# A change to a kernel

A Trainium2 kernel in Tile. Each change is traced through the code before it is run; then its result is given, and at the end why.

## The inputs

From the reference program:

~~~python
kernel_name = 'mk_flamingo_gated_d1_seqx_r2_ee6b0b'
~~~

The reference program's inputs, by name, type and shape:

~~~text
x: float32 [32, 100, 512]
ctx_1024: float32 [32, 722, 512]
mask_BxS2_bk1: bool [32, 722]
g_xattn: float32 [1]
g_ffn: float32 [1]
L0_xattn_W: float32 [512, 512]
L0_xattn_final_v: float32 [1, 512]
L0_ffn_clip_x: float32 [1]
L0_ffn_clip_down: float32 [1]
L0_ffn_w_gate: float32 [1408, 512]
L0_ffn_w_up: float32 [1408, 512]
L0_ffn_w_down: float32 [512, 1408]
~~~

## The kernel

This version passes the check below.

~~~python
import math
from contextlib import ExitStack
from functools import partial
import concourse.bass as bass
import concourse.tile as tile
from concourse import mybir
from concourse.masks import make_identity
from concourse._compat import with_exitstack
F32 = mybir.dt.float32
F32R = mybir.dt.float32r
BF16 = mybir.dt.bfloat16
I32 = mybir.dt.int32
U8 = mybir.dt.uint8
AF = mybir.ActivationFunctionType
ALU = mybir.AluOpType
AX = mybir.AxisListType
PSUM = bass.MemoryType.PSUM
P = 128
B, S, D = 32, 100, 512
S2 = 722
NL = 4
FF = 1408
NFC = D // P
NIC = FF // P
GB = 4
NG = B // GB
NP = B // 2
TB = GB * S
NT = B * S
NTT = NT // P
LN_EPS = 1e-5
QMAX = 127.0
MAGIC = 12582912.0
MASKED = -1e30
def _plan():
    order = [r for g in range(NG) for r in (g, B // 2 - 1 - g, B // 2 + g, B - 1 - g)]
    caps = []
    for r in order:
        u = (B - r) / (B + 1)
        c = S2 // 4 * (u + 0.75 * math.sqrt(u * (1.0 - u) / (B + 2))) + 1.0
        caps.append(min(S2 // 4, 2 * math.ceil(c / 2)))
    return order, caps
ORDER, CAPS = _plan()
NKG = [sum(CAPS[g * GB : (g + 1) * GB]) for g in range(NG)]
KMAX = max(CAPS)
NX = 16
def first_key(i):
    return sum(CAPS[i // GB * GB : i])
class Common:
    def __init__(self, nc, **kw):
        self.nc = nc
        self.__dict__.update(kw)
    def ln_stats(self, pool, src, mv, b):
        nc = self.nc
        st = pool.tile([S, nc.vector.BN_STATS_DIM], F32, tag="bnst", name=f"bnst{b}")
        nc.vector.bn_stats(st, src)
        nc.vector.bn_aggr(mv[:, b, :], st)
    def ln_rstd(self, mv, rstd, b0, n):
        nc, sl = self.nc, slice(b0, b0 + n)
        nc.gpsimd.tensor_scalar(rstd[:, sl], mv[:, sl, 1], LN_EPS, 1.0, ALU.add, ALU.mult)
        nc.gpsimd.tensor_tensor(rstd[:, sl], rstd[:, sl], self.nhalf[:, :n], ALU.pow)
    def ln_apply(self, dst, src, mv, rstd, b):
        self.nc.vector.tensor_scalar(dst, src, mv[:, b, 0:1], rstd[:, b : b + 1], ALU.subtract, ALU.mult)
    def weight_tile(self, pool, ps, src, row0, width, scale_col, dst):
        nc = self.nc
        pieces = [(c, min(D, width - c)) for c in range(0, width, D)]
        name = f"{dst.name}_{row0}"
        ws, wqs, inv = {}, {}, {}
        def load(k):
            c, n = pieces[k]
            ws[k] = pool.tile([P, n], F32, tag="wnat", bufs=4, name=f"wn_{name}_{c}")
            nc.sync.dma_start(out=ws[k], in_=src[row0 : row0 + P, c : c + n])
        def scale():
            big = pool.tile([P, len(pieces)], F32, tag="wbig", name=f"wb_{name}")
            for k in range(len(pieces)):
                nc.vector.tensor_reduce(big[:, k : k + 1], ws[k], AX.X, ALU.max, apply_absolute_value=True)
            if len(pieces) > 1:
                nc.vector.tensor_reduce(big[:, 0:1], big, AX.X, ALU.max)
            nc.vector.tensor_scalar_mul(scale_col, big[:, 0:1], 1.0 / QMAX)
            inv[0] = pool.tile([P, 1], F32, tag="winv", name=f"wi_{name}")
            nc.vector.reciprocal(inv[0], scale_col)
        def quantise(k):
            c, n = pieces[k]
            w = ws.pop(k)
            wqs[k] = pool.tile([P, n], BF16, tag="wq", bufs=4, name=f"wq_{name}_{c}")
            nc.gpsimd.tensor_scalar(w, w, inv[0], MAGIC, ALU.mult, ALU.add)
            nc.gpsimd.tensor_scalar(wqs[k], w, -MAGIC, 1.0, ALU.add, ALU.mult)
        def transpose(k):
            c0, m = pieces[k][0] // P, pieces[k][1] // P
            wq = wqs.pop(k)
            tp = ps.tile([P, m, P], BF16, tag="misc", name=f"wtp_{name}_{c0}")
            for c in range(m):
                nc.tensor.transpose(tp[:, c, :], wq[:, c * P : (c + 1) * P], self.identb)
            nc.scalar.copy(dst[:, c0 : c0 + m, row0 : row0 + P], tp)
        return load, scale, [(partial(quantise, k), partial(transpose, k)) for k in range(len(pieces))]
    def x2_prep(self, pool, ps, xn, i):
        nc = self.nc
        tp = ps.tile([P, NFC, S], F32, tag="misc", name=f"x2tp{i}")
        for c in range(NFC):
            nc.tensor.transpose(tp[:, c, :], xn[:, c * P : (c + 1) * P], self.ident[:S, :S])
        t = pool.tile([P, NFC * S], F32, tag="xs2", name=f"xs2_{i}")
        tp = tp.rearrange("p c s -> p (c s)")
        nc.scalar.copy(t, tp)
        nc.vector.tensor_reduce(self.amax[:, i : i + 1], tp, AX.X, ALU.max, apply_absolute_value=True)
        return lambda: nc.sync.dma_start(out=self.xn2_dram[bass.ds(self.batch(i), 1)].rearrange("o p n -> p (o n)"), in_=t)
    def weight_work(self):
        c = self
        work = [(c.w_gate, i * P, D, c.sg[:, i : i + 1], c.wgT) for i in range(NIC)]
        work += [(c.w_up, i * P, D, c.su[:, i : i + 1], c.wuT) for i in range(NIC)]
        work += [(c.w_down, i * P, FF, c.sd[:, i : i + 1], c.wdT) for i in range(NFC)]
        return work
def general_attention(tc, cm):
    nc = tc.nc
    KC = (S2 + P - 1) // P
    KLAST = S2 - (KC - 1) * P
    NFULL = (KC - 1) * P
    HALVES = ((0, 362), (362, 360))
    with ExitStack() as es:
        p2 = es.enter_context(tc.tile_pool(name="gp2", bufs=2))
        ps_k = es.enter_context(tc.tile_pool(name="gps_k", bufs=2, space=PSUM))
        ps_1 = es.enter_context(tc.tile_pool(name="gps_1", bufs=1, space=PSUM))
        wT = p2.tile([P, NFC, D], F32, name="wT", bufs=1)
        nc.sync.dma_start(out=wT, in_=cm.w_t.rearrange("(c p) h -> p c h", p=P))
        ctxT, vnat, msk, qT, kT, prob, pv, sums = ({} for _ in range(8))
        xr = cm.xr
        def load_x(g):
            for i in range(g * GB, (g + 1) * GB):
                cm.load_x(i)
        def load_ctx(b):
            v = cm.batch(b)
            c = p2.tile([P, S2 * NFC], F32, tag="ctxT", name=f"gctxT{b}")
            nc.sync.dma_start(out=c, in_=cm.ctx_t[bass.ds(v, 1)].rearrange("o p n -> p (o n)"))
            m = p2.tile([S, S2], U8, tag="mask", name=f"gmask{b}")
            nc.sync.dma_start(out=m, in_=cm.mask[bass.ds(v, 1), :].to_broadcast([S, S2]))
            t = p2.tile([P, KC, D], F32, tag="vnat", name=f"gvnat{b}")
            nc.sync.dma_start(out=t[:, : KC - 1, :],
                              in_=cm.ctx_nat[bass.ds(v, 1), :NFULL, :].rearrange("o (c p) d -> p (o c) d", p=P))
            nc.sync.dma_start(out=t[:KLAST, KC - 1, :],
                              in_=cm.ctx_nat[bass.ds(v, 1), NFULL:, :].rearrange("o p d -> p (o d)"))
            ctxT[b], msk[b], vnat[b] = c.rearrange("p (k c e) -> p k c e", c=NFC, e=2), m, t
        def ln1(g):
            for j in range(GB):
                cm.ln_stats(p2, xr[g * GB + j], cm.mv1, g * GB + j)
            cm.ln_rstd(cm.mv1, cm.rstd1, g * GB, GB)
        def ln2(g):
            cm.ln_rstd(cm.mv2, cm.rstd2, g * GB, GB)
            for j in range(GB):
                b = g * GB + j
                cm.ln_apply(xr[b], xr[b], cm.mv2, cm.rstd2, b)
                cm.x2_prep(p2, ps_1, xr[b], b)()
        def q_pair(pr):
            xnT = p2.tile([P, NFC, 2 * S], F32, tag="xnT", name=f"gxnT{pr}", bufs=1)
            for j in range(2):
                b = 2 * pr + j
                xn = p2.tile([S, D], F32, tag="xn", name=f"gxn{b}")
                cm.ln_apply(xn, xr[b], cm.mv1, cm.rstd1, b)
                tp = ps_1.tile([P, NFC, S], F32, tag="misc", name=f"gxtp{b}")
                for c in range(NFC):
                    nc.tensor.transpose(tp[:, c, :], xn[:, c * P : (c + 1) * P], cm.ident[:S, :S])
                nc.scalar.copy(xnT[:, :, j * S : (j + 1) * S], tp)
            q = p2.tile([P, NL, 2 * S], F32, tag="qT", name=f"gqT{pr}")
            for lp in range(NL // 2):
                qp = ps_1.tile([P, 2, 2 * S], F32, tag="misc", name=f"gqp{pr}_{lp}")
                for k in range(2):
                    l = 2 * lp + k
                    for c in range(NFC):
                        nc.tensor.matmul(qp[:, k, :], wT[:, c, l * P : (l + 1) * P], xnT[:, c, :],
                                         start=(c == 0), stop=(c == NFC - 1))
                for k in range(2):
                    l = 2 * lp + k
                    nc.vector.tensor_scalar(q[:, l, :], qp[:, k, :], 0.0, cm.fv[:, l : l + 1], ALU.max, ALU.mult)
            qT[pr] = q
        def k_proj(b, l):
            k = p2.tile([P, S2], F32, tag="kT", name=f"gkT{b}_{l}", bufs=3)
            for k0, n in HALVES:
                kp = ps_k.tile([P, n], F32, tag="kp", name=f"gkp{b}_{l}_{k0}")
                for c in range(NFC):
                    nc.tensor.matmul(kp, wT[:, c, l * P : (l + 1) * P],
                                     ctxT[b][:, k0 // 2 : (k0 + n) // 2, c, :],
                                     start=(c == 0), stop=(c == NFC - 1))
                if k0 == 0:
                    nc.scalar.activation(k[:, :n], kp, AF.Relu)
                else:
                    nc.vector.tensor_scalar_max(k[:, k0:], kp, 0.0)
            kT[b, l] = k
        def scores(b, l):
            k, pr = kT.pop((b, l)), b // 2
            sp = ps_1.tile([S, 2, 512], F32, tag="sc", name=f"gsc{b}_{l}")
            e = p2.tile([S, S2], F32, tag="prob", name=f"gprob{b}_{l}", bufs=3)
            for a, (k0, n) in enumerate(HALVES):
                nc.tensor.matmul(sp[:, a, :n], qT[pr][:, l, (b % 2) * S : (b % 2 + 1) * S], k[:, k0 : k0 + n],
                                 start=True, stop=True)
            for a, (k0, n) in enumerate(HALVES):
                nc.vector.scalar_tensor_tensor(e[:, k0 : k0 + n], msk[b][:, k0 : k0 + n], MASKED, sp[:, a, :n],
                                               ALU.mult, ALU.add)
            nmax = p2.tile([S, 1], F32, tag="nmax", name=f"gnmax{b}_{l}")
            nc.vector.tensor_reduce(nmax, e, AX.X, ALU.max, negate=True)
            if l == 0:
                sums[b] = p2.tile([S, NL], F32, tag="sums", name=f"gsums{b}")
            nc.scalar.activation(e, e, AF.Exp, bias=nmax, accum_out=sums[b][:, l : l + 1])
            prob[b, l] = e
        def prob_t(b, l):
            e = prob.pop((b, l))
            tp = ps_1.tile([P, 2, 512], F32, tag="pT", name=f"gpT{b}_{l}")
            eT = p2.tile([P, KC, S], F32, tag="eT", name=f"geT{b}_{l}")
            for c in range(KC - 1):
                nc.tensor.transpose(tp[:, 0, c * S : (c + 1) * S], e[:, c * P : (c + 1) * P], cm.ident[:S, :S])
            nc.tensor.transpose(tp[:KLAST, 1, :S], e[:, (KC - 1) * P :], cm.ident[:S, :S])
            nc.vector.tensor_copy(eT[:, : KC - 1, :].rearrange("p c s -> p (c s)"), tp[:, 0, : (KC - 1) * S])
            nc.scalar.copy(eT[:KLAST, KC - 1, :], tp[:KLAST, 1, :S])
            return eT
        def attend(b, l, eT):
            if l == 0:
                pv[b] = ps_1.tile([S, D], F32, tag="pv", name=f"gpv{b}")
            cols = slice(l * P, (l + 1) * P)
            for c in range(KC):
                kc = P if c < KC - 1 else KLAST
                nc.tensor.matmul(pv[b][:, cols], eT[:kc, c, :], vnat[b][:kc, c, cols],
                                 start=(c == 0), stop=(c == KC - 1))
            if l == NL - 1:
                r = p2.tile([S, NL], F32, tag="r", name=f"gr{b}")
                nc.vector.reciprocal(r, sums.pop(b))
                nc.vector.tensor_scalar_mul(r, r, cm.tanh_x[:S])
                for ll in range(NL):
                    cols = slice(ll * P, (ll + 1) * P)
                    nc.vector.scalar_tensor_tensor(xr[b][:, cols], pv[b][:, cols], r[:, ll : ll + 1], xr[b][:, cols],
                                                   ALU.mult, ALU.add)
                nc.sync.dma_start(out=cm.x2_dram[bass.ds(cm.batch(b), 1)].rearrange("o s d -> s (o d)"), in_=xr[b])
                cm.ln_stats(p2, xr[b], cm.mv2, b)
        weights = cm.weight_work()
        load_ctx(0)
        load_x(1)
        load_ctx(1)
        ln1(0)
        ln1(1)
        steps = [(b, l) for b in range(B) for l in range(NL)]
        n = len(steps)
        for i in range(n + 2):
            if i < n:
                b, l = steps[i]
                k_proj(b, l)
                if i == 0:
                    q_pair(0)
            eT = prob_t(*steps[i - 2]) if i >= 2 else None
            if 1 <= i <= n:
                scores(*steps[i - 1])
            if i >= 2:
                pb, pl = steps[i - 2]
                attend(pb, pl, eT)
                if pl == NL - 1:
                    if pb + 2 < B:
                        load_ctx(pb + 2)
                    if pb % GB == GB - 1:
                        g = pb // GB
                        ln2(g)
                        if g + 2 < NG:
                            load_x(g + 2)
                            ln1(g + 2)
            if i < n:
                if b % 2 == 1 and l == 1 and b // 2 + 1 < B // 2:
                    q_pair(b // 2 + 1)
                elif weights and b >= 2:
                    load, scale, parts = cm.weight_tile(p2, ps_1, *weights.pop(0))
                    for k in range(len(parts)):
                        load(k)
                    scale()
                    for part in parts:
                        for step in part:
                            step()
        assert not weights
def short_attention(tc, cm):
    nc = tc.nc
    with ExitStack() as es:
        p2 = es.enter_context(tc.tile_pool(name="w2", bufs=2))
        ps = es.enter_context(tc.tile_pool(name="wps", bufs=2, space=PSUM))
        nmask = p2.tile([B, KMAX], BF16, name="nmask", bufs=1)
        cH, cL, xn1, xT, qT, kT, val, prob, xn2, store, bias = ({} for _ in range(11))
        xr = cm.xr
        def load_ctx(g):
            for i in range(g * GB, (g + 1) * GB):
                cm.load_ctx(i)
        def load_v(i):
            v, val[i] = cm.batch(i), []
            for c in range(chunks(i)):
                t = p2.tile([P, D], F32, tag="v", name=f"v{i}_{c}", bufs=11)
                k0 = S2 - (chunks(i) - c) * P
                nc.sync.dma_start(out=t, in_=cm.ctx_nat[bass.ds(v, 1), k0 : k0 + P, :].rearrange("o p d -> p (o d)"))
                val[i].append(t)
        def chunks(i):
            return (CAPS[i] + P - 1) // P
        def split_ctx(g, each=False):
            cH[g] = p2.tile([P, NFC, NKG[g]], F32R, tag="cH", name=f"cH{g}", bufs=1)
            cL[g] = p2.tile([P, NFC, NKG[g]], F32R, tag="cL", name=f"cL{g}", bufs=1)
            pieces = [(first_key(i), CAPS[i]) for i in range(g * GB, (g + 1) * GB)] if each else [(0, NKG[g])]
            for k0, n in pieces:
                r = cm.raw[:, k0 * NFC : (k0 + n) * NFC].rearrange("p (k c e) -> p c k e", c=NFC, e=2)
                H, L = (t[g][:, :, k0 : k0 + n].rearrange("p c (k e) -> p c k e", e=2) for t in (cH, cL))
                nc.scalar.copy(H, r)
                nc.vector.tensor_tensor(L, r, H.bitcast(F32), ALU.subtract)
        def normalise(dst, src, mv, rstd, i):
            nb = p2.tile([S, 1], F32, tag="nb", name=f"nb_{dst.name}", bufs=3)
            nc.vector.scalar_tensor_tensor(nb, mv[:, i, 0:1], -1.0, rstd[:, i : i + 1], ALU.mult, ALU.mult)
            nc.scalar.activation(dst, src, AF.Identity, bias=nb, scale=rstd[:, i : i + 1])
        def ln1(i, n):
            for k in range(i, i + n):
                cm.ln_stats(p2, xr[k], cm.mv1, k)
            cm.ln_rstd(cm.mv1, cm.rstd1, i, n)
        def x_apply(i):
            xn1[i] = p2.tile([S, D], F32, tag="xn", name=f"xn{i}")
            normalise(xn1[i], xr[i], cm.mv1, cm.rstd1, i)
        def x_prep(i):
            g, j = i // GB, i % GB
            if j == 0:
                xT[g] = tuple(p2.tile([P, NFC, TB], F32R, tag=f"xT{n}", name=f"xT{n}{g}", bufs=1) for n in "HL")
            xn = xn1.pop(i)
            tp = ps.tile([P, NFC, S], F32, tag="misc", name=f"xtp{i}")
            for c in range(NFC):
                nc.tensor.transpose(tp[:, c, :], xn[:, c * P : (c + 1) * P], cm.ident[:S, :S])
            H, L = (t[:, :, j * S : (j + 1) * S] for t in xT[g])
            nc.scalar.copy(H, tp)
            nc.vector.tensor_tensor(L, tp, H.bitcast(F32), ALU.subtract)
        def project(dst, l, H, L):
            cols = slice(l * P, (l + 1) * P)
            terms = [(w, t, c) for w, t in ((cm.wH, H), (cm.wL, H), (cm.wH, L)) for c in range(NFC)]
            for n, (w, t, c) in enumerate(terms):
                nc.tensor.matmul(dst, w[:, c, cols], t[:, c, :], start=(n == 0), stop=(n == len(terms) - 1))
        def q_proj(g, l):
            if l == 0:
                qT[g] = p2.tile([P, NL, TB], F32, tag="qT", name=f"qT{g}")
            qp = ps.tile([P, TB], F32, tag="kp", name=f"qp{g}_{l}")
            project(qp, l, *xT[g])
            nc.vector.tensor_scalar(qT[g][:, l, :], qp, 0.0, cm.fv[:, l : l + 1], ALU.max, ALU.mult)
        def k_proj(g, l):
            if l == 0:
                kT[g] = p2.tile([P, NL, NKG[g]], F32, tag="kT", name=f"kT{g}")
            kp = ps.tile([P, NKG[g]], F32, tag="kp", name=f"kp{g}_{l}")
            project(kp, l, cH[g], cL[g])
            nc.scalar.activation(kT[g][:, l, :], kp, AF.Relu)
        units = [(i, h0, NL // chunks(i)) for i in range(B) for h0 in range(0, NL, NL // chunks(i))]
        of_group = [[n for n, u in enumerate(units) if u[0] // GB == g] for g in range(NG)]
        def scores(n):
            i, h0, nh = units[n]
            g, j, c = i // GB, i % GB, CAPS[i]
            w, k0 = chunks(i) * P, first_key(i)
            sp = ps.tile([S, nh, w], F32, tag="sc", name=f"sc{n}")
            nc.tensor.matmul(sp[:, :, :c], cm.pick[:, i : i + 1].to_broadcast([B, S]),
                             nmask[:, KMAX - c :].rearrange("b (o k) -> b o k", o=1).to_broadcast([B, nh, c]),
                             start=True, stop=False)
            for h in range(nh):
                nc.tensor.matmul(sp[:, h, :c], qT[g][:, h0 + h, j * S : (j + 1) * S], kT[g][:, h0 + h, k0 : k0 + c],
                                 start=False, stop=(h == nh - 1))
            e = p2.tile([S, nh, w], F32, tag="e", name=f"e{n}", bufs=3)
            if c < w:
                nc.gpsimd.memset(e[:, :, : w - c], 0.0)
            nmax = p2.tile([S, nh], F32, tag="nmax", name=f"nmax{n}")
            nc.vector.tensor_reduce(nmax, sp[:, :, :c], AX.X, ALU.max, negate=True)
            sums = p2.tile([S, nh], F32, tag="sums", name=f"sums{n}", bufs=3)
            for h in range(nh):
                nc.scalar.activation(e[:, h, w - c :], sp[:, h, :c], AF.Exp, bias=nmax[:, h : h + 1],
                                     accum_out=sums[:, h : h + 1])
            prob[n] = e, sums
        def prob_t(n):
            e, sums = prob[n]
            e = e.rearrange("s h k -> s (h k)")
            tp = ps.tile([P, 4, S], F32, tag="pT", name=f"pT{n}", bufs=1)
            for c in range(4):
                nc.tensor.transpose(tp[:, c, :], e[:, c * P : (c + 1) * P], cm.ident[:S, :S])
            eT = p2.tile([P, 4, S], F32, tag="eT", name=f"eT{n}")
            nc.scalar.copy(eT, tp)
            r = p2.tile([S, units[n][2], 1], F32, tag="r", name=f"r{n}")
            nc.vector.reciprocal(r[:, :, 0], sums)
            nc.vector.tensor_scalar_mul(r, r, cm.tanh_x[:S])
            prob[n] = eT, r
        def attend(n):
            i, h0, nh = units[n]
            eT, r = prob.pop(n)
            m = chunks(i)
            pv = ps.tile([S, nh, P], F32, tag="pv", name=f"pv{n}", bufs=1)
            for h in range(nh):
                cols = slice((h0 + h) * P, (h0 + h + 1) * P)
                for c in range(m):
                    nc.tensor.matmul(pv[:, h, :], eT[:, h * m + c, :], val[i][c][:, cols],
                                     start=(c == 0), stop=(c == m - 1))
            t = p2.tile([S, nh, P], F32, tag="av", name=f"av{n}")
            nc.vector.tensor_tensor(t, pv, r.to_broadcast([S, nh, P]), ALU.mult)
            xs = xr[i][:, h0 * P : (h0 + nh) * P]
            nc.gpsimd.tensor_tensor(xs, xs, t.rearrange("s h d -> s (h d)"), ALU.add)
        def ln2(i):
            cm.ln_stats(p2, xr[i], cm.mv2, i)
            cm.ln_rstd(cm.mv2, cm.rstd2, i, 1)
        def x2_apply(i):
            xn2[i] = p2.tile([S, D], F32, tag="xn2", name=f"xn2_{i}")
            normalise(xn2[i], xr[i], cm.mv2, cm.rstd2, i)
        def x2_prep(i):
            store[i] = cm.x2_prep(p2, ps, xn2.pop(i), i)
        def store_x2(i):
            nc.sync.dma_start(out=cm.x2_dram[bass.ds(cm.batch(i), 1)].rearrange("o s d -> s (o d)"), in_=xr[i])
        def store_xn2(i):
            store.pop(i)()
        ev = []
        def at(time, fn, *a):
            ev.append((time, len(ev), fn, a))
        nc.vector.tensor_scalar_mul(nmask, cm.mrow[:, S2 - KMAX :], MASKED)
        at(-2.0, split_ctx, 0, True)
        for g in range(NG):
            t0 = 8.0 * g
            for l in range(NL):
                at(t0 + (4.5 if g == 0 else 0.5) + l, q_proj, g, l)
                at(t0 + (0.5 if g == 0 else 4.5) + l, k_proj, g, l)
            for j in range(GB):
                i = g * GB + j
                at(t0 + 3.2 + 1.6 * j, load_v, i)
                if g > 0:
                    at(t0 - 11.8 + 2 * j, cm.load_x, i)
                if j % 2 == 0:
                    at(t0 - 6.0 + 1.5 * j, ln1, i, 2)
                at(t0 - (1.2 if g == 1 else 5.0) + (0.3 if g == 1 else 1) * j, x_apply, i)
                at(t0 - (0.45 if g == 1 else 3.9) + (0.25 if g == 1 else 1) * j, x_prep, i)
            if g > 0:
                at(t0 + 0.1, split_ctx, g)
                at(t0 - 6.0, load_ctx, g)
            nu = len(of_group[g])
            for k, n in enumerate(of_group[g]):
                t = t0 + 8.05 + 8.0 * k / nu
                at(t, scores, n)
                at(t + 1.4, prob_t, n)
                at(t + 2.4, attend, n)
                if k + 1 == nu or units[of_group[g][k + 1]][0] != units[n][0]:
                    i = units[n][0]
                    at(t + 3.3, ln2, i)
                    at(t + 4.0, x2_apply, i)
                    at(t + 4.9, x2_prep, i)
                    at(t + 4.4, store_x2, i)
                    at(t + 5.6, store_xn2, i)
        work = cm.weight_work()
        pieces = sum((w[2] + D - 1) // D for w in work)
        t = 1.0
        for w in work:
            load, scale, steps = cm.weight_tile(p2, ps, *w)
            dt = 57.0 / pieces
            for k in range(len(steps)):
                at(t + k * dt, load, k)
            last = t + (len(steps) - 1) * dt
            at(last + 1.2, scale)
            for k, (quantise, transpose) in enumerate(steps):
                at(last + 1.6 + k * dt, quantise)
                at(last + 3.4 + k * dt, transpose)
            t += len(steps) * dt
        for _, _, fn, a in sorted(ev, key=lambda e: e[:2]):
            fn(*a)
@with_exitstack
def gated_xattn_ffn(ctx: ExitStack, tc: tile.TileContext, x, ctx_nat, ctx_t, mask, plan, g_xattn, g_ffn,
                    w_t, final_v, clip_x, clip_down, w_gate, w_up, w_down, out):
    nc = tc.nc
    const = ctx.enter_context(tc.tile_pool(name="const", bufs=1))
    dram = ctx.enter_context(tc.tile_pool(name="dram", bufs=1, space=bass.MemoryType.DRAM))
    x2_dram = dram.tile([B, S, D], F32, name="x2d", tag="x2d")
    xn2_dram = dram.tile([B, P, NFC * S], F32, name="xn2d", tag="xn2d")
    es_w = ExitStack()
    wgu = es_w.enter_context(tc.tile_pool(name="wgu", bufs=1, side="right"))
    wgT = wgu.tile([P, NFC, FF], BF16, name="wgT")
    wuT = wgu.tile([P, NFC, FF], BF16, name="wuT")
    wdT = const.tile([P, NIC, D], BF16, name="wdT")
    sg = const.tile([P, NIC], F32, name="sg")
    su = const.tile([P, NIC], F32, name="su")
    sd = const.tile([P, NFC], F32, name="sd")
    es_a = ExitStack()
    apool = es_a.enter_context(tc.tile_pool(name="att", bufs=1, side="right"))
    mrow = apool.tile([B, S2], U8, name="mrow")
    nc.sync.dma_start(out=mrow, in_=mask)
    pl = const.tile([B, 2 * B + 2], F32, name="plan")
    nc.scalar.dma_start(out=pl, in_=plan)
    place, caps, index, tie = pl[:, :B], pl[0:1, B : 2 * B], pl[:, 2 * B : 2 * B + 1], pl[:, 2 * B + 1 :]
    es_s = ExitStack()
    start = es_s.enter_context(tc.tile_pool(name="start", bufs=1))
    wT = start.tile([P, NFC, D], F32, name="wT")
    for l in range(NL):
        nc.scalar.dma_start(out=wT[:, :, l * P : (l + 1) * P],
                            in_=w_t[:, l * P : (l + 1) * P].rearrange("(c p) h -> p c h", p=P))
    back = start.tile([B, S2], F32, name="back")
    nc.gpsimd.iota(back, [[-1, S2]], base=S2, channel_multiplier=0, allow_small_or_imprecise_dtypes=True)
    ident = const.tile([P, P], F32, name="ident")
    make_identity(nc, ident)
    ones = const.tile([P, P], F32, name="ones")
    nc.vector.memset(ones, 1.0)
    keys = apool.tile([B, 1], F32, name="keys")
    nc.vector.scalar_tensor_tensor(back, mrow, 0.0, back, ALU.is_equal, ALU.mult)
    nc.vector.tensor_reduce(keys, back, AX.X, ALU.max)
    skey = apool.tile([B, 1], F32, name="skey")
    nc.vector.tensor_scalar(skey, keys, float(B), tie, ALU.mult, ALU.add)
    diag = apool.tile([B, B], F32, name="diag")
    nc.vector.tensor_scalar_mul(diag, ident[:B, :B], skey)
    perm = const.tile([1, B], I32, name="perm")
    fits = apool.tile([1, B], F32, name="fits")
    flag = apool.tile([1, 1], I32, name="flag")
    pick = apool.tile([B, B], BF16, name="pick")
    with tc.tile_pool(name="ps_0", bufs=1, space=PSUM) as ps_0:
        krow = ps_0.tile([B, B], F32, name="krow")
        nc.tensor.matmul(krow, ones[:B, :B], diag, start=True, stop=True)
        nc.vector.tensor_scalar(diag, krow, skey, None, ALU.is_gt)
        rank = apool.tile([B, 1], F32, name="rank")
        nc.vector.tensor_reduce(rank, diag, AX.X, ALU.add)
        nc.vector.tensor_scalar(diag, place, rank, None, ALU.is_equal)
        row = ps_0.tile([1, 2, B], F32, name="row")
        nc.tensor.matmul(row[:, 0, :], index, diag, start=True, stop=True)
        nc.tensor.matmul(row[:, 1, :], keys, diag, start=True, stop=True)
        nc.vector.tensor_copy(perm, row[:, 0, :])
        nc.vector.tensor_tensor(fits, row[:, 1, :], caps, ALU.is_le)
        nc.vector.scalar_tensor_tensor(fits, row[:, 1, :], 1.0, fits, ALU.is_ge, ALU.mult)
        nc.vector.tensor_reduce(flag, fits, AX.X, ALU.min)
    nc.vector.tensor_copy(pick, diag)
    regs = {}
    def batch(i):
        if i not in regs:
            regs[i] = nc.values_load(perm[0:1, i : i + 1], engines=[mybir.EngineType.SP], min_val=0, max_val=B - 1,
                                     skip_runtime_bounds_check_because="a batch's index, by its rank")
        return regs[i]
    raw_ctx = apool.tile([P, max(NKG) * NFC], F32, name="raw_ctx")
    xtiles = [apool.tile([S, D], F32, name=f"x{n}") for n in range(NX)]
    xr = {i: xtiles[i % NX] for i in range(B)}
    def load_ctx(i):
        k0, n = first_key(i) * NFC, CAPS[i] * NFC
        nc.sync.dma_start(out=raw_ctx[:, k0 : k0 + n],
                          in_=ctx_t[bass.ds(batch(i), 1), :, S2 * NFC - n :].rearrange("o p n -> p (o n)"))
    def load_x(i):
        nc.sync.dma_start(out=xr[i], in_=x[bass.ds(batch(i), 1)].rearrange("o p d -> p (o d)"))
    for i in range(GB):
        load_ctx(i)
    for i in range(GB):
        load_x(i)
    wH = apool.tile([P, NFC, D], F32R, name="wH")
    wL = apool.tile([P, NFC, D], F32R, name="wL")
    for l in range(NL):
        cols = slice(l * P, (l + 1) * P)
        nc.scalar.copy(wH[:, :, cols], wT[:, :, cols])
        nc.vector.tensor_tensor(wL[:, :, cols], wT[:, :, cols], wH[:, :, cols].bitcast(F32), ALU.subtract)
    es_s.close()
    identb = const.tile([P, P], BF16, name="identb")
    nc.vector.tensor_copy(identb, ident)
    nmagic = const.tile([P, 1], F32, name="nmagic")
    nc.gpsimd.memset(nmagic, -MAGIC)
    pmagic = const.tile([P, 1], F32, name="pmagic")
    nc.gpsimd.memset(pmagic, MAGIC)
    nhalf = const.tile([S, GB], F32, name="nhalf")
    nc.gpsimd.memset(nhalf, -0.5)
    amax = const.tile([P, B], F32, name="amax")
    raw = const.tile([P, 4], F32, name="raw")
    for j, src in enumerate((g_xattn, g_ffn, clip_x, clip_down)):
        nc.gpsimd.dma_start(out=raw[:, j : j + 1], in_=src.rearrange("(o n) -> o n", o=1).to_broadcast([P, 1]))
    act = const.tile([P, 4], F32, name="act")
    nc.scalar.activation(act[:, 2:4], raw[:, 2:4], AF.Sigmoid)
    nc.scalar.activation(act[:, 0:2], raw[:, 0:2], AF.Tanh)
    tanh_x, tanh_f, sig_x, sig_d = (act[:, j : j + 1] for j in range(4))
    fv = const.tile([P, NL], F32, name="fv")
    nc.gpsimd.dma_start(out=fv, in_=final_v)
    mv1 = apool.tile([S, B, 2], F32, name="mv1")
    rstd1 = apool.tile([S, B], F32, name="rstd1")
    mv2 = apool.tile([S, B, 2], F32, name="mv2")
    rstd2 = apool.tile([S, B], F32, name="rstd2")
    cm = Common(nc, ident=ident, identb=identb, nhalf=nhalf, amax=amax, tanh_x=tanh_x, fv=fv, xr=xr, w_t=w_t, wH=wH, wL=wL,
                mv1=mv1, rstd1=rstd1, mv2=mv2, rstd2=rstd2, x2_dram=x2_dram, xn2_dram=xn2_dram,
                w_gate=w_gate, w_up=w_up, w_down=w_down, wgT=wgT, wuT=wuT, wdT=wdT, sg=sg, su=su, sd=sd,
                batch=batch, load_x=load_x, load_ctx=load_ctx, raw=raw_ctx, ctx_nat=ctx_nat, ctx_t=ctx_t, mask=mask, mrow=mrow, pick=pick)
    ok = nc.values_load(flag[0:1, 0:1], min_val=0, max_val=1,
                        skip_runtime_bounds_check_because="the least of zeros and ones")
    first = dict(regs)
    with tc.If(ok == 1, preferred_fallthrough_block=True) as cond:
        short_attention(tc, cm)
    with cond.Else():
        regs.clear()
        regs.update(first)
        general_attention(tc, cm)
    es_a.close()
    small = ctx.enter_context(tc.tile_pool(name="small", bufs=1))
    def global_scale(pool, ps, parts, sig, name):
        mx = pool.tile([P, 1], F32, name=f"mx_{name}")
        nc.vector.tensor_reduce(mx, parts, AX.X, ALU.max)
        row = ps.tile([1, P], F32, name=f"row_{name}", tag="gs", bufs=1)
        nc.tensor.transpose(row, mx, ident)
        gm = pool.tile([1, 1], F32, name=f"gm_{name}")
        nc.vector.tensor_reduce(gm, row, AX.X, ALU.max)
        col = ps.tile([P, 1], F32, name=f"col_{name}", tag="gs", bufs=1)
        nc.tensor.matmul(col, ones[0:1, :], gm, start=True, stop=True)
        sc = pool.tile([P, 1], F32, name=f"sc_{name}")
        nc.vector.tensor_scalar(sc, col, sig, 1.0 / QMAX, ALU.mult, ALU.mult)
        inv = pool.tile([P, 1], F32, name=f"inv_{name}")
        nc.vector.reciprocal(inv, sc)
        return sc, inv
    hpool = ctx.enter_context(tc.tile_pool(name="h", bufs=1))
    h = hpool.tile([P, NIC, NT], F32, name="h")
    hmax = small.tile([P, NG * NIC], F32, name="hmax")
    with tc.tile_pool(name="ffn", bufs=2) as fp, tc.tile_pool(name="ps_f", bufs=3, space=PSUM) as ps_f:
        xs, xq = {}, {}
        def load(g):
            xs[g] = fp.tile([P, GB, NFC, S], F32, name=f"xs{g}", tag="xs")
            nc.sync.dma_start(out=xs[g], in_=xn2_dram[g * GB : (g + 1) * GB].rearrange("j p (c s) -> p j c s", c=NFC))
        def quantise_x(g, parts):
            xq[g] = fp.tile([P, GB, NFC, S], BF16, name=f"xq{g}", tag="xq")
            n = NFC // parts
            for c in range(0, NFC, n):
                t, q = xs[g][:, :, c : c + n, :], xq[g][:, :, c : c + n, :]
                nc.scalar.activation(t, t, AF.Identity, bias=pmagic, scale=sx_inv)
                nc.vector.tensor_scalar(t, t, MAGIC + QMAX, MAGIC - QMAX - 1.0, ALU.min, ALU.max)
                if parts > 1:
                    nc.vector.tensor_scalar(q, t, MAGIC, None, ALU.subtract)
                else:
                    nc.gpsimd.tensor_scalar(q, t, -MAGIC, 1.0, ALU.add, ALU.mult)
        load(0)
        load(1)
        sx, sx_inv = global_scale(small, ps_f, amax, sig_x, "x")
        sgx = small.tile([P, NIC], F32, name="sgx")
        sux = small.tile([P, NIC], F32, name="sux")
        quantise_x(0, NFC)
        nc.vector.tensor_scalar_mul(sgx, sg, sx)
        nc.vector.tensor_scalar_mul(sux, su, sx)
        for g in range(NG):
            for i in range(NIC):
                gp = ps_f.tile([P, TB], F32, name=f"gp{g}_{i}", tag="gp")
                up = ps_f.tile([P, TB], F32, name=f"up{g}_{i}", tag="up")
                for dst, w in ((gp, wgT), (up, wuT)):
                    for c in range(NFC):
                        nc.tensor.matmul(dst, w[:, c, i * P : (i + 1) * P], xq[g][:, :, c, :],
                                         start=(c == 0), stop=(c == NFC - 1))
                hs = h[:, i, g * TB : (g + 1) * TB]
                sl = fp.tile([P, TB], F32, name=f"sl{g}_{i}", tag="sl")
                nc.scalar.activation(sl, gp, AF.Silu, scale=sgx[:, i : i + 1])
                nc.vector.scalar_tensor_tensor(hs, up, sux[:, i : i + 1], sl, ALU.mult, ALU.mult)
                nc.vector.tensor_reduce(hmax[:, g * NIC + i : g * NIC + i + 1], hs, AX.X, ALU.max,
                                        apply_absolute_value=True)
                if i == 2 and g + 1 < NG:
                    quantise_x(g + 1, 1)
                if i == 4 and g + 2 < NG:
                    load(g + 2)
    es_w.close()
    with tc.tile_pool(name="o", bufs=4) as op, tc.tile_pool(name="ps_o", bufs=4, space=PSUM) as ps_o:
        sdp = ps_o.tile([P, D], F32, name="sdp", tag="sdp", bufs=1)
        for c in range(NFC):
            dg = op.tile([P, P], F32, name=f"dg{c}", tag="dg")
            nc.gpsimd.tensor_scalar(dg, ident, sd[:, c : c + 1], 1.0, ALU.mult, ALU.mult)
            nc.tensor.matmul(sdp[:, c * P : (c + 1) * P], ones, dg, start=True, stop=True)
        sh, sh_inv = global_scale(small, ps_o, hmax, sig_d, "h")
        shf = small.tile([P, 1], F32, name="shf")
        oscale = small.tile([P, D], F32, name="oscale")
        x2 = {}
        def load2(t):
            x2[t] = op.tile([P, D], F32, name=f"x2_{t}", tag="x2")
            nc.sync.dma_start(out=x2[t], in_=x2_dram.rearrange("b s d -> (b s) d")[t * P : (t + 1) * P, :])
        for t in range(3):
            load2(t)
        for t in range(NTT):
            hs = h[:, :, t * P : (t + 1) * P]
            hq = op.tile([P, NIC, P], BF16, name=f"hq{t}", tag="hq", bufs=3)
            nc.vector.tensor_scalar(hs, hs, sh_inv, MAGIC, ALU.mult, ALU.add)
            nc.vector.tensor_scalar(hs, hs, MAGIC + QMAX, MAGIC - QMAX - 1.0, ALU.min, ALU.max)
            nc.scalar.activation(hq, hs, AF.Identity, bias=nmagic)
            if t == 0:
                nc.vector.tensor_scalar_mul(shf, sh, tanh_f)
                nc.vector.tensor_scalar_mul(oscale, sdp, shf)
            if t + 3 < NTT:
                load2(t + 3)
            o = ps_o.tile([P, D], F32, name=f"o{t}", tag="o", bufs=3)
            for i in range(NIC):
                nc.tensor.matmul(o, hq[:, i, :], wdT[:, i, :], start=(i == 0), stop=(i == NIC - 1))
            os = op.tile([P, D], F32, name=f"os{t}", tag="os")
            nc.vector.tensor_tensor(os, o, oscale, ALU.mult)
            nc.gpsimd.tensor_tensor(os, os, x2.pop(t), ALU.add)
            nc.sync.dma_start(out=out[t * P : (t + 1) * P, :], in_=os)
def kernel(**inputs):
    import numpy as np
    import concourse.bacc as bacc
    from concourse.bass_utils import run_bass_kernel_spmd
    a = {k: np.asarray(v) for k, v in inputs.items()}
    arrays = {
        "x": a["x"],
        "ctx_nat": a["ctx_1024"],
        "ctx_t": a["ctx_1024"].reshape(B, S2 // 2, 2, NFC, P).transpose(0, 4, 1, 3, 2).reshape(B, P, S2 * NFC),
        "mask": a["mask_BxS2_bk1"],
        "plan": np.stack([np.array(ORDER + CAPS + [b, B - 1 - b], np.float32) for b in range(B)]),
        "g_xattn": a["g_xattn"],
        "g_ffn": a["g_ffn"],
        "w_t": a["L0_xattn_W"].T,
        "final_v": a["L0_xattn_final_v"].reshape(NL, P).T,
        "clip_x": a["L0_ffn_clip_x"],
        "clip_down": a["L0_ffn_clip_down"],
        "w_gate": a["L0_ffn_w_gate"],
        "w_up": a["L0_ffn_w_up"],
        "w_down": a["L0_ffn_w_down"],
    }
    nc = bacc.Bacc("TRN2", target_bir_lowering=False, num_devices=1)
    feeds, args = {}, []
    for name, v in arrays.items():
        v = np.ascontiguousarray(v)
        feeds[f"in_{name}_dram"] = v
        args.append(nc.dram_tensor(f"in_{name}_dram", v.shape, mybir.dt.from_np(v.dtype), kind="ExternalInput").ap())
    args.append(nc.dram_tensor("out_0_dram", (NT, D), F32, kind="ExternalOutput").ap())
    with tile.TileContext(nc) as tc:
        gated_xattn_ffn(tc, *args)
    r = run_bass_kernel_spmd(nc, [feeds], core_ids=[0])
    return r.results[0]["out_0_dram"].reshape(B, S, D)
~~~

## The check

Each version is built for the chip and then run in the instruction-level simulator with its race detector on. The run must end, and the outputs must be finite and agree with the reference within bounds. A version can fail by a data race, a semaphore race, a deadlock, NaN or inf, wrong values, a read of memory that it has not written, or a refusal by the build. The simulator fills memory that was never written with NaN and refuses most reads of bytes that still belong to an earlier tile. Tile gives a tile its slot at its first write; tiles of one tag take their slots in the order in which the code first writes them, while other ready work may be reordered; a deadlock over slots is found when the kernel is built. The race detector takes semaphore waits and drains, with what follows from them, as order. Queue order serves between TensorE's matmuls and transposes, except in the row-tile case below; on another engine it does not order a compute instruction's write after an earlier compute instruction's read, whatever the distance. It also counts as data races, when nothing orders them, two engines on one PSUM bank and 32-partition quadrant, reads included; two matmuls from different row tiles of one tiling mode into one bank and quadrant; and two Pool instructions in which different Q7 cores both read or both write the same 16 partitions, the cores being counted from each operand's start partition. A wait on an engine's compute instruction covers its earlier compute instructions. Most reads of SBUF or PSUM bytes last written under another tensor's name are refused, padding included.

## Change 1, to the kernel above

~~~diff
--- before.py
+++ after.py
@@ -1,6 +1,8 @@
 import math
 from contextlib import ExitStack
 from functools import partial
+from heapq import heapify, heappop, heappush
+from types import GeneratorType
 import concourse.bass as bass
 import concourse.tile as tile
 from concourse import mybir
@@ -44,6 +46,27 @@
 NKG = [sum(CAPS[g * GB : (g + 1) * GB]) for g in range(NG)]
 KMAX = max(CAPS)
 NX = 16
+def run_events(events):
+    heap = list(events)
+    heapify(heap)
+    n = len(heap)
+    while heap:
+        time, _, fn = heappop(heap)
+        gen = fn()
+        if not isinstance(gen, GeneratorType):
+            continue
+        delay = next(gen, None)
+        if delay is not None:
+            heappush(heap, (time + delay, n, partial(resumed, gen)))
+            n += 1
+def resumed(gen):
+    return gen
+def finished(gen):
+    while True:
+        try:
+            next(gen)
+        except StopIteration as end:
+            return end.value
 def first_key(i):
     return sum(CAPS[i // GB * GB : i])
 class Common:
@@ -91,6 +114,7 @@
             tp = ps.tile([P, m, P], BF16, tag="misc", name=f"wtp_{name}_{c0}")
             for c in range(m):
                 nc.tensor.transpose(tp[:, c, :], wq[:, c * P : (c + 1) * P], self.identb)
+            yield 0.1
             nc.scalar.copy(dst[:, c0 : c0 + m, row0 : row0 + P], tp)
         return load, scale, [(partial(quantise, k), partial(transpose, k)) for k in range(len(pieces))]
     def x2_prep(self, pool, ps, xn, i):
@@ -100,6 +124,7 @@
             nc.tensor.transpose(tp[:, c, :], xn[:, c * P : (c + 1) * P], self.ident[:S, :S])
         t = pool.tile([P, NFC * S], F32, tag="xs2", name=f"xs2_{i}")
         tp = tp.rearrange("p c s -> p (c s)")
+        yield 0.1
         nc.scalar.copy(t, tp)
         nc.vector.tensor_reduce(self.amax[:, i : i + 1], tp, AX.X, ALU.max, apply_absolute_value=True)
         return lambda: nc.sync.dma_start(out=self.xn2_dram[bass.ds(self.batch(i), 1)].rearrange("o p n -> p (o n)"), in_=t)
@@ -147,7 +172,7 @@
             for j in range(GB):
                 b = g * GB + j
                 cm.ln_apply(xr[b], xr[b], cm.mv2, cm.rstd2, b)
-                cm.x2_prep(p2, ps_1, xr[b], b)()
+                finished(cm.x2_prep(p2, ps_1, xr[b], b))()
         def q_pair(pr):
             xnT = p2.tile([P, NFC, 2 * S], F32, tag="xnT", name=f"gxnT{pr}", bufs=1)
             for j in range(2):
@@ -264,9 +289,9 @@
                     for k in range(len(parts)):
                         load(k)
                     scale()
-                    for part in parts:
-                        for step in part:
-                            step()
+                    for quantise, transpose in parts:
+                        quantise()
+                        finished(transpose())
         assert not weights
 def short_attention(tc, cm):
     nc = tc.nc
@@ -296,18 +321,21 @@
                 r = cm.raw[:, k0 * NFC : (k0 + n) * NFC].rearrange("p (k c e) -> p c k e", c=NFC, e=2)
                 H, L = (t[g][:, :, k0 : k0 + n].rearrange("p c (k e) -> p c k e", e=2) for t in (cH, cL))
                 nc.scalar.copy(H, r)
+                yield 0.1 if each else 0.4
                 nc.vector.tensor_tensor(L, r, H.bitcast(F32), ALU.subtract)
         def normalise(dst, src, mv, rstd, i):
             nb = p2.tile([S, 1], F32, tag="nb", name=f"nb_{dst.name}", bufs=3)
             nc.vector.scalar_tensor_tensor(nb, mv[:, i, 0:1], -1.0, rstd[:, i : i + 1], ALU.mult, ALU.mult)
+            yield 0.05
             nc.scalar.activation(dst, src, AF.Identity, bias=nb, scale=rstd[:, i : i + 1])
         def ln1(i, n):
             for k in range(i, i + n):
                 cm.ln_stats(p2, xr[k], cm.mv1, k)
+                yield 0.2
             cm.ln_rstd(cm.mv1, cm.rstd1, i, n)
         def x_apply(i):
             xn1[i] = p2.tile([S, D], F32, tag="xn", name=f"xn{i}")
-            normalise(xn1[i], xr[i], cm.mv1, cm.rstd1, i)
+            yield from normalise(xn1[i], xr[i], cm.mv1, cm.rstd1, i)
         def x_prep(i):
             g, j = i // GB, i % GB
             if j == 0:
@@ -317,7 +345,9 @@
             for c in range(NFC):
                 nc.tensor.transpose(tp[:, c, :], xn[:, c * P : (c + 1) * P], cm.ident[:S, :S])
             H, L = (t[:, :, j * S : (j + 1) * S] for t in xT[g])
+            yield 0.12
             nc.scalar.copy(H, tp)
+            yield 0.12
             nc.vector.tensor_tensor(L, tp, H.bitcast(F32), ALU.subtract)
         def project(dst, l, H, L):
             cols = slice(l * P, (l + 1) * P)
@@ -329,12 +359,14 @@
                 qT[g] = p2.tile([P, NL, TB], F32, tag="qT", name=f"qT{g}")
             qp = ps.tile([P, TB], F32, tag="kp", name=f"qp{g}_{l}")
             project(qp, l, *xT[g])
+            yield 0.6
             nc.vector.tensor_scalar(qT[g][:, l, :], qp, 0.0, cm.fv[:, l : l + 1], ALU.max, ALU.mult)
         def k_proj(g, l):
             if l == 0:
                 kT[g] = p2.tile([P, NL, NKG[g]], F32, tag="kT", name=f"kT{g}")
             kp = ps.tile([P, NKG[g]], F32, tag="kp", name=f"kp{g}_{l}")
             project(kp, l, cH[g], cL[g])
+            yield 0.6
             nc.scalar.activation(kT[g][:, l, :], kp, AF.Relu)
         units = [(i, h0, NL // chunks(i)) for i in range(B) for h0 in range(0, NL, NL // chunks(i))]
         of_group = [[n for n, u in enumerate(units) if u[0] // GB == g] for g in range(NG)]
@@ -352,8 +384,10 @@
             e = p2.tile([S, nh, w], F32, tag="e", name=f"e{n}", bufs=3)
             if c < w:
                 nc.gpsimd.memset(e[:, :, : w - c], 0.0)
+            yield 0.25
             nmax = p2.tile([S, nh], F32, tag="nmax", name=f"nmax{n}")
             nc.vector.tensor_reduce(nmax, sp[:, :, :c], AX.X, ALU.max, negate=True)
+            yield 0.12
             sums = p2.tile([S, nh], F32, tag="sums", name=f"sums{n}", bufs=3)
             for h in range(nh):
                 nc.scalar.activation(e[:, h, w - c :], sp[:, h, :c], AF.Exp, bias=nmax[:, h : h + 1],
@@ -366,6 +400,7 @@
             for c in range(4):
                 nc.tensor.transpose(tp[:, c, :], e[:, c * P : (c + 1) * P], cm.ident[:S, :S])
             eT = p2.tile([P, 4, S], F32, tag="eT", name=f"eT{n}")
+            yield 0.1
             nc.scalar.copy(eT, tp)
             r = p2.tile([S, units[n][2], 1], F32, tag="r", name=f"r{n}")
             nc.vector.reciprocal(r[:, :, 0], sums)
@@ -381,29 +416,32 @@
                 for c in range(m):
                     nc.tensor.matmul(pv[:, h, :], eT[:, h * m + c, :], val[i][c][:, cols],
                                      start=(c == 0), stop=(c == m - 1))
+            yield 0.25
             t = p2.tile([S, nh, P], F32, tag="av", name=f"av{n}")
             nc.vector.tensor_tensor(t, pv, r.to_broadcast([S, nh, P]), ALU.mult)
+            yield 0.18
             xs = xr[i][:, h0 * P : (h0 + nh) * P]
             nc.gpsimd.tensor_tensor(xs, xs, t.rearrange("s h d -> s (h d)"), ALU.add)
         def ln2(i):
             cm.ln_stats(p2, xr[i], cm.mv2, i)
+            yield 0.2
             cm.ln_rstd(cm.mv2, cm.rstd2, i, 1)
         def x2_apply(i):
             xn2[i] = p2.tile([S, D], F32, tag="xn2", name=f"xn2_{i}")
-            normalise(xn2[i], xr[i], cm.mv2, cm.rstd2, i)
+            yield from normalise(xn2[i], xr[i], cm.mv2, cm.rstd2, i)
         def x2_prep(i):
-            store[i] = cm.x2_prep(p2, ps, xn2.pop(i), i)
+            store[i] = yield from cm.x2_prep(p2, ps, xn2.pop(i), i)
         def store_x2(i):
             nc.sync.dma_start(out=cm.x2_dram[bass.ds(cm.batch(i), 1)].rearrange("o s d -> s (o d)"), in_=xr[i])
         def store_xn2(i):
             store.pop(i)()
         ev = []
         def at(time, fn, *a):
-            ev.append((time, len(ev), fn, a))
+            ev.append((time, len(ev), partial(fn, *a)))
         nc.vector.tensor_scalar_mul(nmask, cm.mrow[:, S2 - KMAX :], MASKED)
         at(-2.0, split_ctx, 0, True)
         for g in range(NG):
-            t0 = 8.0 * g
+            t0 = 8.0 * g + (1.2 if g else 0.0)
             for l in range(NL):
                 at(t0 + (4.5 if g == 0 else 0.5) + l, q_proj, g, l)
                 at(t0 + (0.5 if g == 0 else 4.5) + l, k_proj, g, l)
@@ -413,9 +451,9 @@
                 if g > 0:
                     at(t0 - 11.8 + 2 * j, cm.load_x, i)
                 if j % 2 == 0:
-                    at(t0 - 6.0 + 1.5 * j, ln1, i, 2)
-                at(t0 - (1.2 if g == 1 else 5.0) + (0.3 if g == 1 else 1) * j, x_apply, i)
-                at(t0 - (0.45 if g == 1 else 3.9) + (0.25 if g == 1 else 1) * j, x_prep, i)
+                    at(t0 - 6.2 + 1.3 * j, ln1, i, 2)
+                at(t0 - (1.9 if g == 1 else 5.0) + (0.3 if g == 1 else 1) * j, x_apply, i)
+                at(t0 - (1.4 if g == 1 else 3.9) + (0.3 if g == 1 else 1) * j, x_prep, i)
             if g > 0:
                 at(t0 + 0.1, split_ctx, g)
                 at(t0 - 6.0, load_ctx, g)
@@ -446,8 +484,8 @@
                 at(last + 1.6 + k * dt, quantise)
                 at(last + 3.4 + k * dt, transpose)
             t += len(steps) * dt
-        for _, _, fn, a in sorted(ev, key=lambda e: e[:2]):
-            fn(*a)
+        with tc.manual_schedule():
+            run_events(ev)
 @with_exitstack
 def gated_xattn_ffn(ctx: ExitStack, tc: tile.TileContext, x, ctx_nat, ctx_t, mask, plan, g_xattn, g_ffn,
                     w_t, final_v, clip_x, clip_down, w_gate, w_up, w_down, out):
~~~

### Trace

1. Hunks in order.
- `run_events`, `resumed`, `finished`: a heap runs each event to its next `yield` and re-queues it at `time + delay`.
- `transpose`, `Common.x2_prep`: `yield 0.1` between the PE writes of a `misc` PSUM tile and its evacuation.
- General path: `finished(...)` around both generators.
- `split_ctx`, `normalise`, `ln1`, `x_apply`, `x_prep`: yields; tags `cH`, `cL`, `nb`, `xn`, `xTH`, `xTL`, `misc`.
- `q_proj`, `k_proj`: evacuation of `kp` into `qT`/`kT` 0.6 later.
- `scores`, `prob_t`, `attend`, `ln2`, `x2_apply`, `x2_prep`: yields; tags `sc`, `e`, `pT`, `eT`, `r`, `pv`, `av`, `xn2`, `xs2`.
- `t0` gains 1.2 for g ≥ 1; new times for `ln1`, `x_apply`, `x_prep`.
- The sorted loop becomes `run_events` under `tc.manual_schedule()`. No instruction, operand, shape or `bufs` changes.

2. Does the driver drop a tail? `resumed` returns the generator, `next(gen, None)` runs the next segment, and None ends it. Plain events return None and are skipped after running. The index `n` starts at `len(heap)`, so ties never compare partials. `store[i] = yield from` and `finished` both deliver the lambda. In the general path `finished(transpose())` and `finished(cm.x2_prep(...))()` exhaust at once, giving the old order.

3. Unit counts. CAPS: r=0 gives 180, r=7 148, r=8 144, r=10 132, r=11 128, r=15 106. So j=0 always has 2 chunks (nh=2), j=1 has 2 chunks only for g=5,6,7, and j=2,3 have one. Hence nu=5 for g ≤ 4 (spacing 1.6) and nu=6 for g ≥ 5 (1.333).

4. Is head 3 read before it is written? `k_proj(g,3)` starts at t0+7.5, and `nc.scalar.activation(kT[g][:, l, :], kp, AF.Relu)` is now traced at t0+8.1; for g=0 the same holds for `qT[0][:, 3, :]` at 8.1. The first `scores` is at t0+8.05, earlier. That unit is `(i, 0, 2)` and reads `kT[g][:, h0 + h, ...]` for heads 0 and 1, written at t0+5.1 and 6.1. Heads 2 and 3 are first read by k=1 at t0+9.38 or later. The nh=2 of step 3 closes it.

5. Front chain.
- `ln1` j=0: stats at t0−6.2 and −6.0, `ln_rstd` −5.8; `x_apply` from −5.0.
- `ln1` j=2: −3.6, −3.4, rstd −3.2; `x_apply` j=2 at −3.0 (g=1: −1.3).
- `load_x` j=1 at −9.8 and j=3 at −5.8 precede those stats.
- `xn` (2 slots), g=1: writes −1.85, −1.55, −1.25, −0.95; reads −1.4, −1.1, −0.8, −0.5. Tile 2 follows the read of tile 0, tile 3 that of tile 1.
- The last `L` of `xT[g]` is at t0−0.26 (g=1) or −0.66; `q_proj` reads from t0+0.5.
- `xT` has `bufs=1`: `xT[1]` is first written at 7.92, after the matmuls of `q_proj(0,3)` at 7.5; for g ≥ 2 at t0−3.78, after t0−4.5.
Every writer precedes its reader in the trace.

6. Context. `split_ctx(0, True)` ends at −1.6 and `k_proj(0,0)` is at 0.5. For g ≥ 1 `H` is at t0+0.1, after the matmuls of `k_proj(g−1,3)` at t0−0.5 or earlier, and `L` at t0+0.5 precedes t0+4.5. Does `load_ctx(g+1)` overwrite `cm.raw` before the delayed subtract? It comes at t0+2.0 (3.2 for g=0), after it.

7. Back chain, from unit time t: `nmax` +0.25, exps and `prob[n]` +0.37, `prob_t` +1.4, `eT` and `r` +1.5, `attend` +2.4, multiply +2.65, Pool add +2.83, `ln2` +3.3, rstd +3.5, `x2_apply` +4.0 and +4.05, `store_x2` +4.4, `x2_prep` +4.9 and +5.0, `store_xn2` +5.6. The one-slot tags are held 0.1 (`pT`) and 0.25 (`pv`), below the 1.333 spacing. `r` lives 1.15, `eT` 0.9, `e` 1.4 with three slots. `kp` tiles live 0.6 and start at least 1.0 apart. `qT[g]` is first written at t0+1.1, while `qT[g−2]` is last read by t0−1.28. All fit.

8. Are three `misc` tiles (2 slots) ever live together? `x_prep` holds 0.24, the others 0.1. With dt = 57/34 = 1.6765, weight transposes start at 4.4 + m·dt for m = 0..21 and 24..35. For g ≥ 1 `x_prep` starts at 7.8, 8.1, 8.4, 8.7, then 13.3–16.3, 21.3–24.3, up to 53.3–56.3. `x2_prep` starts at 14.55, 16.15, 17.75, 19.35, 23.75, 25.35, ..., 39.75, ..., 44.55, 47.75, ..., 55.48, 58.15.
- 7.753 weight, 7.8 x, 8.1 x: the first two end at 7.853 and 8.04.
- 14.3 x, 14.459 weight, 14.55 x2: `nc.vector.tensor_tensor(L, tp, ...)` ends the first at 14.54, just ahead.
- 16.135 weight, 16.15 x2, 16.3 x: ended at 16.235 and 16.25.
- 24.3/24.518, 31.224/31.3, 44.55/44.635, 46.3/46.312, 55.3/55.48, 56.3/56.371 are pairs only.
The peak is two tiles.

9. `v` (11 slots) in strict trace order: at t0+3.2 group g−2 has finished (last attend by t0+1.12), group g−1 holds at most 6 tiles and 2 are new, 8 in all. Batch 0 of g−1 frees its two by t0+4.05, before the load at t0+4.8, so 8 stays the peak.

10. Weight tags. For `w_down`, the next weight's first load at last+1.676 follows `quantise(0)` at last+1.6, and its second at last+3.35 follows last+3.28, leaving three `wnat` tiles of four. `wq` lives 1.8, two of four. No shortage appears.

11. `xr` reuse, NX=16. `load_x(i)` at t0(g−4)+20.2+2j or later overwrites the tile whose last read is `store_x2` at t+4.4: at most t0(g−4)+14.05 for j=0 and +19.12 for j=3. The load comes later in the trace, so the write is tracked after that read.

12. Engines on one bank. In `x_prep` and `x2_prep` ScalarE and VectorE both read `tp`. The Trainium skill, "PSUM — Partial Sum Buffer", counts two readers on one bank and quadrant as a collision. In `x_prep` the subtract reads `H`, the copy's output, so it waits for it; in `x2_prep` Tile's same-bank tracking within a tile serializes the pair. `nmask` is written at `nc.vector.tensor_scalar_mul(nmask, ...)` ahead of every event. The body of `tc.manual_schedule()` is not printed.

13. Weighing. No read precedes its write in the new trace, and no tag needs more slots than it has, even in strict trace order. The riskiest new access is `scores` at t0+8.05 ahead of the head-3 evacuation at t0+8.1, closed by `NL // chunks(i)` = 2 for the first batch of each group; next is the 14.54/14.55 margin on `misc`. The remaining doubt is a refusal or slot deadlock under `manual_schedule`. The version is expected to pass.

Verdict before the run: it passes the check (chance of passing: 77 in 100).

### Result

The version passed the check.

## Why change 1 passed

A near version read memory that it had not written, or went out of bounds:

~~~text
RuntimeError: Attempt to read data for sbuf tensor xTL1_512 (id: 106) accessed memory that's potentially conflicting with
  - xTL0_230 (line 342, id: 65)
~~~

From that version to this one:

~~~diff
--- before.py
+++ after.py
@@ -442,5 +442,5 @@
         at(-2.0, split_ctx, 0, True)
         for g in range(NG):
-            t0 = 8.0 * g
+            t0 = 8.0 * g + (1.2 if g else 0.0)
             for l in range(NL):
                 at(t0 + (4.5 if g == 0 else 0.5) + l, q_proj, g, l)
@@ -453,6 +453,6 @@
                 if j % 2 == 0:
                     at(t0 - 6.2 + 1.3 * j, ln1, i, 2)
-                at(t0 - (1.2 if g == 1 else 5.0) + (0.3 if g == 1 else 1) * j, x_apply, i)
-                at(t0 - (0.45 if g == 1 else 3.9) + (0.25 if g == 1 else 1) * j, x_prep, i)
+                at(t0 - (1.9 if g == 1 else 5.0) + (0.3 if g == 1 else 1) * j, x_apply, i)
+                at(t0 - (1.4 if g == 1 else 3.9) + (0.3 if g == 1 else 1) * j, x_prep, i)
             if g > 0:
                 at(t0 + 0.1, split_ctx, g)
~~~

The place that the near version broke is the hand-over of the one-slot `xT` tiles to group 1. `x_prep` now writes `L` in its third segment, 0.12 + 0.12 = 0.24 after its start, and `q_proj` reads `t[:, c, :]` over all four batches in its first segment.

In the near version t0 = 8.0 for g=1. `x_prep` j=3 starts at 8.0 − 0.45 + 0.75 = 8.3, so `nc.vector.tensor_tensor(L, tp, H.bitcast(F32), ALU.subtract)` is traced at 8.54, after `q_proj(1,0)` at 8.5. The `(cm.wH, L)` matmuls read the j=3 columns of `xTL1` while the `bufs=1` slot still held `xTL0` there. The message names both tensors; these columns are inferred from the times. The rule is the check's: most reads of bytes last written under another tensor's name are refused. In the original kernel `x_prep` ran whole at 8.3, ahead of 8.5.

The line `t0 - (1.4 if g == 1 else 3.9) + (0.3 if g == 1 else 1) * j` starts j=3 at t0−0.5, so `L` lands at t0−0.26, 0.76 before the read. The 1.2 in `t0` keeps the other end: j=0 writes `H` at 9.2 − 1.4 + 0.12 = 7.92, after `q_proj(0,3)` reads `xT[0]` at 7.5. Without it that write would come at 6.72 (not run).

On a chip. No chip run of this version is shown, and a pass in the simulator leaves that open.

The trace in hindsight. Step 5 decided it: last `L` at t0−0.26 against the read at t0+0.5, and the first write of `xT[1]` at 7.92 after 7.5. This is the hand-over that the near version broke, though step 13 ranked `scores` and `misc` as riskier. Step 9's "8 stays the peak" is false: for g=6 and 7, group g−1 has nu=6 and its batch 1 is last read by `attend` at t0+6.45, after the load at t0+6.4, so nine `v` tiles are live then. That still fits 11 slots. Step 12 noted that the body of `tc.manual_schedule()` is not printed, and step 13 kept a doubt for it; the pass settles the refusal and slot-deadlock doubts for build and simulator.

To carry over. When event functions are split by yields, add the delays to find the trace time of the last write that each reader needs, in the columns or heads that it reads, and compare it with that reader's time. For a `bufs=1` tag, also check that the first write follows the previous tile's last read.
